# A change to a kernel

A Trainium2 kernel in raw Bass. Each change is traced through the code before it is run; then its result is given, and at the end why.

## The inputs

From the reference program:

~~~python
kernel_name = 'mk_gnn_ffn_d1_gnn_r8_9b589e'
~~~

The reference program's inputs, by name, type and shape:

~~~text
x: float32 [6250, 256]
src: int32 [200000]
dst: int32 [200000]
edge_attr_4: float32 [200000, 4]
edge_attr_8: float32 [200000, 8]
node_vec1: float32 [6250, 1]
L0_gnn_W_sc0: float32 [64, 64]
L0_gnn_W_sc1: float32 [64, 64]
L0_gnn_W_lin1_0: float32 [64, 64]
L0_gnn_W_lin1_1: float32 [64, 64]
L0_gnn_fc_w0: float32 [8, 64]
L0_gnn_fc_w1: float32 [64, 256]
L0_gnn_W_lin2_0: float32 [128, 64]
L0_gnn_W_lin2_1: float32 [128, 64]
L0_ffn_router_w: float32 [8, 256]
L0_ffn_w1: float32 [8, 256, 256]
L0_ffn_b1: float32 [8, 256]
L0_ffn_w2: float32 [8, 256, 256]
L0_ffn_b2: float32 [8, 256]
~~~

## The kernel

This version passes the check below. Parts that the changes do not touch are left out, as marked.

~~~python
from contextlib import ExitStack
import numpy as np
import concourse.bass as bass
from concourse import mybir
F32 = mybir.dt.float32
I32 = mybir.dt.int32
U32 = mybir.dt.uint32
ALU = mybir.AluOpType
ACT = mybir.ActivationFunctionType
AX = mybir.AxisListType
P = 128
N, E = 6250, 200000
MUL, NB, RN = 64, 8, 64
D = 4 * MUL
Y = 2 * D
NT = -(-N // P)
SUBS, QS = 4, 4
WIN = QS * P
GROUP = SUBS * WIN
GT = SUBS * QS
NG = -(-E // GROUP)
BLK = 4
NBLK = -(-NG // BLK)
NGP = NBLK * BLK
EPAD = NGP * GROUP
RANKS = P // SUBS
NE, TOPK = 8, 2
CT = 2
CW = CT * P
NC = -(-NT // CT)
NTP = NC * CT
NPAD = NTP * P
# ... lines 33 to 35 left out
C_S = float(np.float32(np.sin(np.pi / 8.0)))
C_X = float(np.float32(np.cos(np.pi / 8.0)))
INV_M = 1.0 / np.sqrt(MUL)
# ... lines 39 to 43 left out
S_AT, _at = {}, 0
for _d, (_a, _b) in REACH.items():
    S_AT[_d] = _at
    _at += _b - _a
S_COLS = _at
DRIFT = 32
JLOW = -DRIFT
JCOLS = 64 + 2 * DRIFT
def since(eng, sem, value):
    if not isinstance(value, int) or value > 0:
        eng.wait_ge(sem, value)
# ... lines 55 to 57 left out
def by_groups(eng, step):
# ... lines 59 to 61 left out
    with eng.Fori(2, NG // 8) as i:
        for s in range(8):
            step(i, s)
    for s in range(NG % 8):
        step(NG // 8, s)
class Chain:
    def __init__(self, eng, sem):
        self.eng, self.sem, self.count = eng, sem, 0
    def then(self, ins):
# ... lines 71 to 80 stand in the diff
            return ctx.enter_context(nc.sbuf_tensor(name, shape, dt))
        def semw(name):
            return whole.enter_context(nc.semaphore(name))
        zcol = sb("zcol", [P, NTP])
        ident = sb("ident", [P, P])
        ones = sb("ones", [P, P])
        eps_col = sb("eps_col", [P, 1])
        wl2 = sb("wl2", [P, 2, MUL])
        wsc_s = sb("wsc_s", [P, 2, P])
# ... lines 90 to 92 left out
        b1_s = sb("b1_s", [P, NE, 2])
        b2_s = sb("b2_s", [NE, D])
        fc0_s = sb("fc0_s", [48, P])
        fc1_s = sb("fc1_s", [P, D])
        riota = sb("riota", [P, RANKS])
        jota = sb("jota", [P, JCOLS])
        eighth = sb("eighth", [P, NE])
        rank = sb("rank", [P, NG * GT])
        ncol = sb("ncol", [P, NG])
# ... lines 102 to 116 stand in the diff
        with ExitStack() as c1:
            def s1(name, shape, dt=F32):
# ... lines 119 to 135 stand in the diff
            base_i = s1("base_i", [NG, 2, SUBS], I32)
            base_f = s1("base_f", [NG, 2, SUBS])
            base_b = s1("base_b", [P, NG, SUBS], I32)
            ncol_i = s1("ncol_i", [P, NG], I32)
# ... lines 140 to 194 stand in the diff
                    chain.then(pool.iota(nodes[:, :], [[1, 1]], base=0, channel_multiplier=STEP_NODES, allow_small_or_imprecise_dtypes=True))
# ... lines 196 to 213 stand in the diff
                    for h in range(2):
# ... lines 215 to 314 stand in the diff
            def s2(name, shape, dt=F32):
                return sb(name, shape, dt, c2)
            def sem(name):
                return c2.enter_context(nc.semaphore(name))
            hid = [s2(f"hid{v}", [P, 2, WIN]) for v in range(2)]
            xs = [s2(f"xs{v}", [P, QS, SUBS, D]) for v in range(2)]
            mid = [s2(f"mid{q}", [P, SUBS, Y]) for q in range(QS)]
            eq = s2("eq", [P, GT, RANKS])
            sel = [s2(f"sel{v}", [P, GT, 4, RANKS]) for v in range(2)]
            part = [s2(f"part{k}", [P, Y]) for k in range(8)]
            S = s2("S", [P, S_COLS])
            yT = s2("yT", [P, 4, CW])
            xnT = s2("xnT", [P, CT, D])
            X = [s2(f"X{k}", [P, CT, D]) for k in range(2)]
# ... lines 329 to 348 left out
            pair = c2.enter_context(nc.psum_tensor("pair", [P, 2, 512], F32))
            misc = pair[:, 0, :]
            h_ps = pair[:, 1, :].rearrange("p (m n) -> p m n", m=2)
            e_ps = c2.enter_context(nc.psum_tensor("e_ps", [P, CT, D], F32))
            pool_went_on, dve_went_on, g_went_on = sem("pool_went_on"), sem("dve_went_on"), sem("g_went_on")
            xs_in = [[sem(f"xs_in{v}{q}") for q in range(QS)] for v in range(2)]
            hid_mm, silu_done, w_mm, eq_done, sel_done, mid_done, y_mm, part_done = (
                sem("hid_mm"), sem("silu_done"), sem("w_mm"), sem("eq_done"), sem("sel_done"), sem("mid_done"), sem("y_mm"), sem("part_done"))
            S_done, yT_mm, yT_taken, o_mm, o_taken = sem("S_done"), sem("yT_mm"), sem("yT_taken"), sem("o_mm"), sem("o_taken")
            X_in = [sem(f"X_in{k}") for k in range(2)]
            X_last_in, xnT_in = sem("X_last_in"), sem("xnT_in")
            bn2, var2, std_done, norm_step, tn_done, X_done = sem("bn2"), sem("var2"), sem("std_done"), sem("norm_step"), sem("tn_done"), sem("X_done")
            tnT_mm, tnT_taken, logit_mm, shift_step, shifted, powered, top_step, comb_done = (
                sem("tnT_mm"), sem("tnT_taken"), sem("logit_mm"), sem("shift_step"), sem("shifted"), sem("powered"), sem("top_step"), sem("comb_done"))
            combT_mm, combT_taken, bias_mm, bias_added = sem("combT_mm"), sem("combT_taken"), sem("bias_mm"), sem("bias_added")
            up_mm, gelu_done, down_mm, acc_done = sem("up_mm"), sem("gelu_done"), sem("down_mm"), sem("acc_done")
            out_done = [sem(f"out_done{k}") for k in range(2)]
            out_last = sem("out_last")
            g_const, g_zero, g_cleared, g_in, g_src, g_gather, g_old, g_put = (
                sem("g_const"), sem("g_zero"), sem("g_cleared"), sem("g_in"), sem("g_src"), sem("g_gather"), sem("g_old"), sem("g_put"))
            g_hid, g_silu, g_w, g_sel, g_row, g_sum, g_new, g_dve, g_y_in, g_out = (
# ... lines 370 to 380 left out
            def yT_mms(pe, c, k, half, sources):
                n, begun = 0, False
                for ub in (2 * half, 2 * half + 1):
                    to = misc[:, (ub % 2) * CW:(ub % 2 + 1) * CW]
                    for slot, a, b, at in sources:
                        last = pe.matmul(to[:, a:b], part[slot][:, ub * P:(ub + 1) * P], at, start=not begun, stop=True, skip_group_check=True)
                        begun = True
                last.then_inc(yT_mm, 1)
# ... lines 389 to 425 left out
                        last = pe.matmul(e_ps[:, t, :], g_s[e % 2][:, m, t * P:(t + 1) * P], w2_s[:, e, m, :], start=(m == 0), stop=(m == 1))
                last.then_inc(down_mm, 1)
            def gelus(act, c, e, tiles):
                for m in range(2):
# ... lines 430 to 438 stand in the diff
                last.then_inc(bn2, 1)
                dve.wait_ge(bn2, c + 1)
                dve.sem_inc(dve_went_on, 1)
                for t in range(tiles):
                    last = dve.bn_aggr(mv2[:, t, :], st2[:, t, :])
                last.then_inc(var2, 1)
            def norms(dve, c, xb, tiles):
                dve.reciprocal(rstd2[:, 0:tiles], std2[:, 0:tiles]).then_inc(norm_step, 1)
# ... lines 447 to 451 left out
                dve.tensor_tensor(xb[:, 0:tiles, :], xb[:, 0:tiles, :], tn[:, 0:tiles, :], ALU.add).then_inc(X_done, 1)
            def shifts(dve, c, tiles):
                logit = misc[:, 0:tiles * NE].rearrange("p (t e) -> p t e", e=NE)
                dve.tensor_reduce(top[0][:, 0:tiles], logit, AX.X, ALU.max).then_inc(shift_step, 1)
                dve.wait_ge(shift_step, c + 1)
                dve.tensor_tensor(rest[:, 0:tiles, :], logit, top[0][:, 0:tiles, None].to_broadcast((P, tiles, NE)), ALU.subtract).then_inc(shifted, 1)
            def choose(dve, c, k, tiles):
# ... lines 459 to 487 left out
                dve.tensor_tensor(comb[k][:, 0:tiles, :], pick[0][:, 0:tiles, :], wide(top[2]), ALU.mult).then_inc(comb_done, 1)
            def bias_add(dve, c, xb, tiles):
                dve.tensor_tensor(xb[:, 0:tiles, :], misc[:, 0:tiles * D].rearrange("p (t d) -> p t d", t=tiles), xb[:, 0:tiles, :], ALU.add).then_inc(bias_added, 1)
# ... lines 491 to 502 left out
            def segment(pe, c, acc, lhs, m, first):
                to = acc.rearrange("p (b u) -> p b u", u=MUL)
# ... lines 505 to 513 left out
            def exists(c):
                return not isinstance(c, int) or c >= 0
            with nc.Block() as block:
                @block.sync
                def _(sp):
                    bad = sp.value_load(flag[0:1, 0:1], min_val=0, max_val=1)
                    with sp.If(bad == 0):
                        xt = x.rearrange("(t p) d -> p t d", p=P)
                        ot = out.rearrange("(t p) d -> p t d", p=P)
                        def load_chunk(c, k, j):
                            if isinstance(c, int) and c == LASTC:
                                sp.dma_start(X_last[:, :, :], xt[:, CT * c:NT, :]).then_inc(X_last_in, 16)
                            else:
# ... lines 527 to 533 stand in the diff
                                sp.dma_start(ot[:, CT * c:NT, :], X_last[:, :, :]).then_inc(out_last, 16)
                            else:
                                sp.dma_start(ot[:, bass.ds(CT * c, CT), :], X[k][:, :, :]).then_inc(out_done[k], 16)
                        def step(i, s):
                            g, b, r, half = 8 * i + s, 2 * i + s // 4, s % 4, s // 4
                            if r == 0:
                                if exists(b - 1):
                                    load_chunk(b - 1, 1 - half, i if half else i - 1)
                                if not isinstance(b, int) or 1 <= b < NBLK - 1:
# ... lines 543 to 548 stand in the diff
                            if r == 3 and exists(b - 2):
                                store_chunk(b - 2, half)
                        by_groups(sp, step)
                        load_chunk(LASTC, LASTC % 2, 0)
# ... lines 553 to 557 left out
                    with sp.Else():
                        sp.wait_ge(g_zero, 1)
                        with sp.Fori(0, NTP) as t:
                            sp.dma_start(y_sums[bass.ds(t * P, P), :], part[0][:, :]).then_inc(g_cleared, 16)
                        sp.wait_ge(g_cleared, 16 * NTP)
                        with sp.Fori(0, NBLK) as b:
                            for col in range(BLK * GT):
                                r, q, pos = col // GT, col % GT // SUBS, col % SUBS
                                par, h, n = pos // 2, pos % 2, b * (BLK * GT) + col
                                sp.dma_start(e8_s[0][0:NB, 0:P], e8[bass.ds(b * BLK + r, 1), h, par * NB:(par + 1) * NB, q * P:(q + 1) * P].rearrange("g f e -> (g f) e")).then_inc(g_in, 16)
                                with nc.allow_non_contiguous_dma(reason="one value a partition"):
                                    sp.dma_start(src_s[0][:, 0:1], src[bass.ds(b, 1), :, col:col + 1].rearrange("b p t -> (b p) t")).then_inc(g_src, 16)
                                    sp.dma_start(dcol_i[:, :], dst[:, bass.ds(n, 1)]).then_inc(g_src, 16)
                                sp.dma_start(sh_s[0][:, 0, :], sh[bass.ds(b, 1), :, col * 4:col * 4 + 4].rearrange("b p t -> (b p) t")).then_inc(g_src, 16)
                                sp.wait_ge(g_put, 16 * (n + 1))
                                sp.sem_inc(g_went_on, 1)
                        with sp.Fori(0, NC) as c:
# ... lines 575 to 581 stand in the diff
                            sp.sem_inc(g_went_on, 1)
                @block.gpsimd
                def _(pool):
                    pool.affine_select(out=before[:, :], in_=ones[:, :], compare_op=ALU.is_gt, fill=0.0,
                                       base=0, pattern=[[-1, P]], channel_multiplier=1).then_inc(g_const, 1)
                    def hold(sem, value):
                        pool.wait_ge(sem, value)
                        pool.sem_inc(pool_went_on, 1)
                    bad = pool.value_load(flag[0:1, 0:1], min_val=0, max_val=1)
# ... lines 591 to 605 left out
                    with pool.Else():
                        with pool.Fori(0, NGP * GT) as s:
                            hold(g_src, 48 * (s + 1))
                            pool.indirect_dma_start(xs[0][:, 0, 0, :], None, h_table,
                                                    bass.IndirectOffsetOnAxis(ap=src_s[0][:, 0:1], axis=0)).then_inc(g_gather, 16)
                            hold(g_row, 2 * (s + 1))
                            hold(g_gather, 16 * (s + 1))
                            pool.indirect_dma_start(part[1][:, :], None, y_sums,
                                                    bass.IndirectOffsetOnAxis(ap=row_s[0][:, 0:1], axis=0)).then_inc(g_old, 16)
                            hold(g_new, s + 1)
                            pool.indirect_dma_start(y_sums, bass.IndirectOffsetOnAxis(ap=row_s[1][:, 0:1], axis=0), part[0][:, :], None,
                                                    bounds_check=NPAD - 1, oob_is_err=False).then_inc(g_put, 16)
                        pool.wait_ge(g_put, 16 * NGP * GT)
                @block.scalar
                def _(act):
                    bad = act.value_load(flag[0:1, 0:1], min_val=0, max_val=1)
                    with act.If(bad == 0):
                        def silu(g, v):
                            act.wait_ge(hid_mm, g + 1)
                            since(act, w_mm, 4 * g - 4)
                            act.activation(hid[v][:, :, :], pair[:, :, :], ACT.Silu, scale=HID_SCALE).then_inc(silu_done, 1)
                        def take_part(g, slot, b, r):
                            act.wait_ge(y_mm, 4 * g + 4)
                            since(act, yT_mm, 2 * b if r == 3 else 2 * b - 2)
                            act.copy(part[slot][:, :], y_ps[:, :]).then_inc(part_done, 1)
                        def deviation(c):
                            act.wait_ge(var2, c + 1)
                            act.activation(std2[:, 0:tiles_of(c)], mv2[:, 0:tiles_of(c), 1], ACT.Sqrt, bias=eps_col[:, 0:1]).then_inc(std_done, 1)
# ... lines 634 to 722 left out
                def _(pe):
                    bad = pe.value_load(flag[0:1, 0:1], min_val=0, max_val=1)
                    pe.wait_ge(moe_w_in, 32)
                    with pe.If(bad == 0):
# ... lines 727 to 836 left out
                        pe.wait_ge(o_taken, c)
# ... lines 838 to 847 left out
                        pe.wait_ge(o_taken, c + 1)
# ... lines 849 to 874 left out
                    with pe.Else():
                        with pe.Fori(0, NGP * GT) as s:
                            pe.wait_ge(g_in, 16 * (s + 1))
                            pe.matmul(misc[0:RN, 0:P], fc0_s[0:NB, 0:RN], e8_s[0][0:NB, 0:P], start=True, stop=True).then_inc(g_hid, 1)
# ... lines 879 to 881 left out
                            pe.transpose(h_ps[:, 0, 0:P], S[:, 0:P], ident[:, :]).then_inc(g_sum, 1)
                            pe.wait_ge(g_sel, 3 * s + 3)
                            for c in range(4):
                                last = segment(pe, c, y_ps[:, :], sel[0][:, c, :, :].rearrange("p a r -> p (a r)"), mid[0][:, 0, :], c == 0)
# ... lines 886 to 895 stand in the diff
                            tnT_mms(pe, c, CT)
                            pe.wait_ge(tnT_taken, c + 1)
                            logit_mms(pe, c, 0, CT)
# ... lines 899 to 909 left out
                def _(dve):
                    dve.memset(part[0][:, :], 0.0).then_inc(g_zero, 1)
                    bad = dve.value_load(flag[0:1, 0:1], min_val=0, max_val=1)
                    with dve.If(bad == 0):
                        def compare(g):
                            since(dve, sel_done, 4 * g)
                            dve.tensor_tensor(eq[:, :, :], riota[:, None, :].to_broadcast((P, GT, RANKS)),
                                              rank[:, bass.ds(g * GT, GT)][:, :, None].to_broadcast((P, GT, RANKS)), ALU.is_equal).then_inc(eq_done, 1)
                        def select(g, v, half, r, i, q):
# ... lines 919 to 922 left out
                            since(dve, y_mm, 4 * g + q - 7)
                            at = r * GT + q * SUBS
                            dve.tensor_tensor(sel[v][:, q * SUBS:(q + 1) * SUBS, :, :], eq[:, q * SUBS:(q + 1) * SUBS, None, :].to_broadcast((P, SUBS, 4, RANKS)),
                                              sh_s[half][:, at:at + SUBS, :, None].to_broadcast((P, SUBS, 4, RANKS)), ALU.mult).then_inc(sel_done, 1)
                        def messages(g, v, k, q):
                            dve.wait_ge(w_mm, 4 * g + q + 1)
                            full = not isinstance(g, int) or g < NG - 1
                            dve.wait_ge(xs_in[v][q], 64 * k + 64 if full else 64 * k + 16 * len([p for p in range(SUBS) if g * GROUP + WINDOW_AT[p] * WIN < E]))
                            since(dve, y_mm, 4 * g + q - 3)
# ... lines 932 to 941 stand in the diff
                            if isinstance(c, int) and c == LASTC:
                                dve.wait_ge(X_last_in, 16)
                            else:
                                dve.wait_ge(X_in[k], 16 * j + 16)
                            since(dve, tn_done, c)
                            residuals(dve, c, x_tile(c, k), tiles_of(c))
                        def norm(c, k):
                            dve.wait_ge(std_done, c + 1)
                            since(dve, tnT_mm, c)
# ... lines 951 to 1023 left out
                    with dve.Else():
                        dve.wait_ge(g_const, 1)
                        with dve.Fori(0, NGP * GT) as s:
# ... lines 1027 to 1031 left out
                            dve.tensor_scalar(S[:, 0:P], dcol[:, 0:1].to_broadcast((P, P)), 1.0, None, ALU.mult).then_inc(g_sel, 1)
                            dve.tensor_scalar(row_s[0][:, :], dcol[:, :], 1.0, None, ALU.mult).then_inc(g_row, 1)
# ... lines 1034 to 1039 left out
                            step(3, dve.scalar_tensor_tensor(S[:, 2 * P:3 * P], same, 1.0, before[:, :], ALU.mult, ALU.mult, accum_out=first[:, 0:1]))
                            step(4, dve.tensor_scalar(first[:, 1:2], first[:, 0:1], SKIP, dcol[:, 0:1], ALU.mult, ALU.add))
                            dve.tensor_copy(row_s[1][:, :], first[:, 1:2]).then_inc(g_row, 1)
                            dve.wait_ge(g_w, s + 1)
                            dve.wait_ge(g_gather, 16 * (s + 1))
                            products(dve, w_ps[0][:, 0, 0:1, :], xs[0][:, 0, 0:1, :], mid[0][:, 0:1, :]).then_inc(g_sel, 1)
                            dve.wait_ge(g_sum, 2 * s + 2)
# ... lines 1047 to 1052 stand in the diff
                            dve.wait_ge(std_done, c + 1)
                            norms(dve, c, X[0], CT)
                            dve.wait_ge(logit_mm, c + 1)
                            shifts(dve, c, CT)
# ... lines 1057 to 1067 left out
def kernel(x, src, dst, edge_attr_4, edge_attr_8, node_vec1, L0_gnn_W_sc0, L0_gnn_W_sc1, L0_gnn_W_lin1_0,
# ... lines 1069 to 1072 left out
    def padded(a, rows, value=0):
        a = np.asarray(a)
        out = np.full((rows,) + a.shape[1:], value, a.dtype)
        out[:a.shape[0]] = a
        return out
# ... lines 1078 to 1092 left out
    dst_pad = padded(dst, EPAD, N - 1)
    dst_nat = padded(dst_pad[:NG * GROUP], EPAD + GROUP, NPAD)
    dst_nat[NG * GROUP] = N - 1
    starts = dst_nat[:NG * GROUP + WIN:WIN]
    here = starts[:-1].reshape(NG, SUBS)
    in_place = here[:, WINDOW_AT]
    e8 = padded(edge_attr_8, EPAD).reshape(NGP, 2, 2, P, QS, NB)
    w_sc = [on_diagonal(L0_gnn_W_sc0, L0_gnn_W_sc1), on_diagonal(L0_gnn_W_sc1, L0_gnn_W_sc1)]
# ... lines 1101 to 1107 stand in the diff
        "firsts": np.stack([here, starts[1:].reshape(NG, SUBS)], axis=1),
        "bases": np.concatenate([in_place.reshape(SUBS, NG), in_place.T]),
        "sh": by_block(padded(edge_attr_4, EPAD)),
        "e8": e8.transpose(0, 1, 2, 5, 4, 3).reshape(NGP, 2, 2 * NB, WIN),
        "wlin": np.stack(w_lin, axis=1), "wsc": np.stack(w_sc, axis=1),
        "fc0": on_diagonal(L0_gnn_fc_w0, L0_gnn_fc_w0), "fc1": L0_gnn_fc_w1, "w_l20": L0_gnn_W_lin2_0, "w_l21": L0_gnn_W_lin2_1,
        "router_t": np.asarray(L0_ffn_router_w).T[order].reshape(2, P, NE).transpose(1, 0, 2),
        "w1": np.asarray(L0_ffn_w1)[:, order, :].reshape(NE, 2, P, D).transpose(2, 0, 1, 3),
# ... lines 1116 to 1129 left out
~~~

## The check

Each version is built for the chip and then run in the instruction-level simulator with its race detector on. The run must end, and the outputs must be finite and agree with the reference within bounds. A version can fail by a data race, a semaphore race, a deadlock, NaN or inf, wrong values, a read of memory that it has not written, or a refusal by the build. The simulator fills memory that was never written with NaN and refuses most reads of bytes that still belong to an earlier tile. The race detector takes semaphore waits and drains, with what follows from them, as order. Queue order serves between TensorE's matmuls and transposes, except in the row-tile case below; on another engine it does not order a compute instruction's write after an earlier compute instruction's read, whatever the distance. It also counts as data races, when nothing orders them, two engines on one PSUM bank and 32-partition quadrant, reads included; two matmuls from different row tiles of one tiling mode into one bank and quadrant; and two Pool instructions in which different Q7 cores both read or both write the same 16 partitions, the cores being counted from each operand's start partition. A wait on an engine's compute instruction covers its earlier compute instructions. Most reads of SBUF or PSUM bytes last written under another tensor's name are refused, padding included.

## Change 1, to the kernel above

~~~diff
--- before.py
+++ after.py
@@ -71,10 +71,10 @@
         self.count += 1
         ins.then_inc(self.sem, 1)
         self.eng.wait_ge(self.sem, self.count)
-def gnn_moe(nc, x, z, src, dst, dst_nat, firsts, bases, sh, e8, wlin, wsc, fc0, fc1, w_l20, w_l21,
+def gnn_moe(nc, x, z, zt, src, dst, dst_nat, firsts, bases, sh, e8, wlin, wsc, fc0, fc1, w_l20, w_l21,
             router_t, w1, b1, w2, b2, out):
     h_table = nc.dram_tensor("h_table", (NT * P, D), F32, kind="Internal").ap()
-    xnT_d = nc.dram_tensor("xnT_d", (NTP, P, D), F32, kind="Internal").ap()
+    xnT_d = nc.dram_tensor("xnT_d", (NC, P, CT, D), F32, kind="Internal").ap()
     y_sums = nc.dram_tensor("y_sums", (NPAD, Y), F32, kind="Internal").ap()
     with ExitStack() as whole:
         def sb(name, shape, dt=F32, ctx=whole):
@@ -102,15 +102,19 @@
         flag = sb("flag", [1, 1], I32)
         src_s = [sb(f"src_s{k}", [P, BLK * GT], I32) for k in range(2)]
         sh_s = [sb(f"sh_s{k}", [P, BLK * GT, 4]) for k in range(2)]
+        zrow = sb("zrow", [P, CW])
         e8_s = [sb(f"e8_s{v}", [48, WIN]) for v in range(2)]
         src_in = [semw(f"src_in{k}") for k in range(2)]
         sh_in = [semw(f"sh_in{k}") for k in range(2)]
         e8_in = [semw(f"e8_in{v}") for v in range(2)]
         moe_w_in = semw("moe_w_in")
+        zrow_in = semw("zrow_in")
         def load_src(sp, b, half):
             sp.dma_start(src_s[half][:, :], src[bass.ds(b, 1), :, :].rearrange("b p t -> (b p) t")).then_inc(src_in[half], 16)
         def load_sh(sp, b, half):
             sp.dma_start(sh_s[half][:, :, :].rearrange("p t c -> p (t c)"), sh[bass.ds(b, 1), :, :].rearrange("b p t -> (b p) t")).then_inc(sh_in[half], 16)
+        def load_z(sp, c):
+            sp.dma_start(zrow[:, :], z[:, bass.ds(c * CW, CW)].to_broadcast((P, CW))).then_inc(zrow_in, 16)
         def load_e8(sp, g, v):
             for h in range(2):
                 sp.dma_start(e8_s[v][32 * h:32 * h + 2 * NB, :], e8[bass.ds(g, 1), h, :, :].rearrange("g f e -> (g f) e")).then_inc(e8_in[v], 16)
@@ -119,17 +123,17 @@
                 return sb(name, shape, dt, c1)
             def sem(name):
                 return c1.enter_context(nc.semaphore(name))
-            CHUNKS, PER = 7, NT // 7
+            LOADS = [(0, 3), (3, 7), (7, 14), (14, 21), (21, 28), (28, 35), (35, 42), (42, 49)]
+            PAIRS = NC
             X_all = s1("X_all", [P, NT, D])
             st = s1("st", [P, NT, 6])
             mv = s1("mv", [P, NT, 2])
-            rstd = s1("rstd", [P, NT])
+            rz = s1("rz", [P, NT])
             std = s1("std", [P, NT])
             wlin_s = s1("wlin_s", [P, 2, P])
-            xn = [s1(f"xn{u}", [P, D]) for u in range(4)]
-            xnT1 = [s1(f"xnT_all{u}", [P, D]) for u in range(4)]
-            hrow = [s1(f"hrow{u}", [P, D]) for u in range(4)]
-            z_h = s1("z_h", [P, NT])
+            xn = [s1(f"xn{u}", [P, CT, D]) for u in range(3)]
+            xnT_p = [s1(f"xnT_p{u}", [P, CT, D]) for u in range(4)]
+            hrow = [s1(f"hrow{u}", [P, CT, D]) for u in range(4)]
             dst_a = s1("dst_a", [NG, GROUP + 1], I32)
             dst_i = s1("dst_i", [P, NG * GT], I32)
             diff = s1("diff", [NG, GROUP])
@@ -140,55 +144,65 @@
             nodes = s1("nodes", [P, 1])
             off = s1("off", [P, NG])
             bad = s1("bad", [P, 8])
-            tps = [c1.enter_context(nc.psum_tensor(f"tps{u}", [P, 512], F32)) for u in range(2)]
-            lin_ps = [c1.enter_context(nc.psum_tensor(f"lin_ps{u}", [P, 512], F32)) for u in range(2)]
+            tps = [c1.enter_context(nc.psum_tensor(f"tps{u}", [P, CT, D], F32)) for u in range(2)]
+            lin_ps = [c1.enter_context(nc.psum_tensor(f"lin_ps{u}", [P, CT, D], F32)) for u in range(2)]
             flag_ps = c1.enter_context(nc.psum_tensor("flag_ps", [P, 512], F32))
-            x_in = [sem(f"x_in{c}") for c in range(CHUNKS)]
+            x_in = [sem(f"x_in{c}") for c in range(len(LOADS))]
             w_in, wl_in, z_in, dst_in, base_in = sem("w_in"), sem("wl_in"), sem("z_in"), sem("dst_in"), sem("base_in")
-            pool_const, pool_step = sem("pool_const"), sem("pool_step")
+            pool_const, pool_step, check_step = sem("pool_const"), sem("pool_step"), sem("check_step")
             dve_step, bn_done, var_ready, std_ready = sem("dve_step"), sem("bn_done"), sem("var_ready"), sem("std_ready")
-            const_ready, z_ready = sem("const_ready"), sem("z_ready")
+            const_ready, w_scaled = sem("const_ready"), sem("w_scaled")
             xn_ready, tr_ready, xnT_ready, lin_ready, h_ready = (
                 sem("xn_ready"), sem("tr_ready"), sem("xnT_ready"), sem("lin_ready"), sem("h_ready"))
             h_out = [sem(f"h_out{u}") for u in range(4)]
             xnT_out = [sem(f"xnT_out{u}") for u in range(4)]
             bad_ready, bad_ps = sem("bad_ready"), sem("bad_ps")
+            def pair_tiles(p):
+                return min(CT, NT - CT * p)
+            def load_of(t):
+                return next(c for c, (a, b) in enumerate(LOADS) if a <= t < b)
             with nc.Block() as block:
                 @block.sync
                 def _(sp):
                     sp.dma_start(dst_a[:, :], bass.AP(dst_nat.tensor, 0, [[GROUP, NG], [1, GROUP + 1]])).then_inc(dst_in, 16)
                     sp.dma_start(base_i[:, :, :], firsts).then_inc(dst_in, 16)
-                    xt = x.rearrange("(t p) d -> p t d", p=P)
-                    for c in range(CHUNKS):
-                        sp.dma_start(X_all[:, c * PER:(c + 1) * PER, :], xt[:, c * PER:(c + 1) * PER, :]).then_inc(x_in[c], 16)
                     sp.dma_start(dst_i[:, :], dst[:, 0:NG * GT]).then_inc(base_in, 16)
                     sp.dma_start(base_b[:, :, :].rearrange("p g j -> p (g j)"),
                                  bases.rearrange("j g -> (j g)")[None, 0:NG * SUBS].to_broadcast((P, NG * SUBS))).then_inc(base_in, 16)
                     for j in range(SUBS):
                         sp.dma_start(ncol_i[j * RANKS:(j + 1) * RANKS, :],
                                      bases[SUBS + j:SUBS + j + 1, :].to_broadcast((RANKS, NG))).then_inc(base_in, 16)
-                    for k in range(2):
-                        load_src(sp, k, k)
-                        load_sh(sp, k, k)
-                        load_e8(sp, k, k)
-                    for t in range(NT):
-                        u = t % 4
-                        sp.wait_ge(xnT_ready, t + 1)
-                        sp.dma_start(xnT_d[t, :, :], xnT1[u][:, :]).then_inc(xnT_out[u], 16)
-                        if t == NT - 1:
-                            sp.dma_start(xnT_d[NT, :, :], xnT1[u][:, :]).then_inc(xnT_out[u], 16)
-                        sp.wait_ge(h_ready, t + 1)
-                        sp.dma_start(h_table[t * P:(t + 1) * P, :], hrow[u][:, :]).then_inc(h_out[u], 16)
+                    for p in range(PAIRS):
+                        u, n = p % 4, pair_tiles(p)
+                        sp.wait_ge(xnT_ready, p + 1)
+                        sp.dma_start(xnT_d[p, :, 0:n, :], xnT_p[u][:, 0:n, :]).then_inc(xnT_out[u], 16)
+                        if n < CT:
+                            sp.dma_start(xnT_d[p, :, n:CT, :], xnT_p[u][:, 0:CT - n, :]).then_inc(xnT_out[u], 16)
+                        sp.wait_ge(h_ready, p + 1)
+                        sp.dma_start(h_table.rearrange("(t p) d -> p t d", p=P)[:, CT * p:CT * p + n, :], hrow[u][:, 0:n, :]).then_inc(h_out[u], 16)
+                        if p == PAIRS // 2:
+                            for k in range(2):
+                                load_src(sp, k, k)
+                                load_sh(sp, k, k)
+                                load_e8(sp, k, k)
+                            load_z(sp, 0)
                     for u in range(4):
-                        sp.wait_ge(h_out[u], 16 * len(range(u, NT, 4)))
-                        sp.wait_ge(xnT_out[u], 16 * (len(range(u, NT, 4)) + (u == (NT - 1) % 4)))
+                        sp.wait_ge(h_out[u], 16 * len(range(u, PAIRS, 4)))
+                        sp.wait_ge(xnT_out[u], 16 * (len(range(u, PAIRS, 4)) + (u == (PAIRS - 1) % 4)))
                 @block.gpsimd
                 def _(pool):
+                    xt = x.rearrange("(t p) d -> p t d", p=P)
+                    for c, (a, b) in enumerate(LOADS[:3]):
+                        pool.dma_start(X_all[:, a:b, :], xt[:, a:b, :]).then_inc(x_in[c], 16)
                     chain = Chain(pool, pool_step)
                     chain.then(pool.memset(ident[:, :], 0.0))
                     pool.memset(ones[:, :], 1.0)
                     chain.then(pool.affine_select(out=ident[:, :], in_=ident[:, :], compare_op=ALU.not_equal, fill=1.0,
                                                   base=0, pattern=[[-1, P]], channel_multiplier=1))
+                    pool.sem_inc(pool_const, 1)
+                    for c, (a, b) in enumerate(LOADS):
+                        if c >= 3:
+                            pool.dma_start(X_all[:, a:b, :], xt[:, a:b, :]).then_inc(x_in[c], 16)
                     chain.then(pool.iota(riota[:, :], [[1, RANKS]], base=0, channel_multiplier=0, allow_small_or_imprecise_dtypes=True))
                     chain.then(pool.iota(jota[:, :], [[1, JCOLS]], base=JLOW, channel_multiplier=0, allow_small_or_imprecise_dtypes=True))
                     chain.then(pool.iota(eighth[:, :], [[-1, NE]], base=NE, channel_multiplier=0, allow_small_or_imprecise_dtypes=True))
@@ -196,18 +210,62 @@
                     for j in range(SUBS):
                         chain.then(pool.iota(off[j * RANKS:(j + 1) * RANKS, :], [[-STEP_NODES, NG]], base=0, channel_multiplier=1,
                                              allow_small_or_imprecise_dtypes=True))
-                    pool.sem_inc(pool_const, 1)
-                    pool.wait_ge(x_in[CHUNKS - 1], 16)
+                    chain.then(pool.memset(bad[:, :], 0.0))
+                    pool.wait_ge(dst_in, 16 * 2)
+                    pool.tensor_copy(base_f[:, :, :], base_i[:, :, :])
+                    chain.then(pool.tensor_tensor(diff[:, :], dst_a[:, 1:GROUP + 1], dst_a[:, 0:GROUP], ALU.subtract))
+                    chain.then(pool.tensor_scalar(diff[:, :], diff[:, :], 0.0, None, ALU.is_lt))
+                    chain.then(pool.tensor_reduce(bad[0:NG, 0:1], diff[:, :], AX.X, ALU.add))
+                    chain.then(pool.tensor_tensor(bad[0:NG, 2:3], base_f[:, 0, 0:1], nodes[0:NG, :], ALU.subtract))
+                    chain.then(pool.tensor_tensor(diff[:, 0:SUBS], base_f[:, 1, :], base_f[:, 0, :], ALU.subtract))
+                    chain.then(pool.tensor_scalar(diff[:, 0:SUBS], diff[:, 0:SUBS], float(RANKS - 1), None, ALU.is_gt))
+                    chain.then(pool.tensor_reduce(bad[0:NG, 1:2], diff[:, 0:SUBS], AX.X, ALU.add))
+                    chain.then(pool.tensor_scalar(bad[:, 3:4], bad[:, 2:3], float(DRIFT - 1), None, ALU.is_gt))
+                    chain.then(pool.tensor_scalar(bad[:, 5:6], bad[:, 2:3], float(-DRIFT), None, ALU.is_lt))
+                    chain.then(pool.tensor_tensor(bad[:, 0:1], bad[:, 0:1], bad[:, 1:2], ALU.add))
+                    chain.then(pool.tensor_tensor(bad[:, 3:4], bad[:, 3:4], bad[:, 5:6], ALU.add))
+                    pool.tensor_tensor(bad[:, 4:5], bad[:, 0:1], bad[:, 3:4], ALU.add).then_inc(bad_ready, 1)
+                    pool.wait_ge(base_in, 16 * 6)
+                    pool.tensor_tensor(rank[:, :].rearrange("p (g q j) -> p g q j", q=QS, j=SUBS), dst_i[:, :].rearrange("p (g q j) -> p g q j", q=QS, j=SUBS),
+                                       base_b[:, :, None, :].to_broadcast((P, NG, QS, SUBS)), ALU.subtract)
+                    pool.tensor_tensor(ncol[:, :], ncol_i[:, :], off[:, :], ALU.add)
+                    pool.wait_ge(x_in[len(LOADS) - 1], 16)
                     pool.dma_start(w1_s[:, :, :, :], w1).then_inc(moe_w_in, 16)
                     pool.dma_start(w2_s[:, :, :, :], w2).then_inc(moe_w_in, 16)
                 @block.scalar
                 def _(act):
-                    act.dma_start(zcol[:, :], z).then_inc(z_in, 16)
+                    act.dma_start(zcol[:, :], zt).then_inc(z_in, 16)
                     act.dma_start(wlin_s[:, :, :], wlin).then_inc(w_in, 16)
                     act.dma_start(wsc_s[:, :, :], wsc).then_inc(wl_in, 16)
                     act.dma_start(wl2[:, 0, :], w_l20).then_inc(wl_in, 16)
                     for h in range(2):
                         act.dma_start(wl2[(1 - h) * MUL:(2 - h) * MUL, 1, :], w_l21[h * MUL:(h + 1) * MUL, :]).then_inc(wl_in, 16)
+                    act.wait_ge(w_in, 16)
+                    act.mul(wlin_s[:, :, :], wlin_s[:, :, :], float(INV_M)).then_inc(w_scaled, 1)
+                    act.wait_ge(const_ready, 1)
+                    def deviation(c):
+                        a, b = LOADS[c]
+                        act.wait_ge(var_ready, c + 1)
+                        act.activation(std[:, a:b], mv[:, a:b, 1], ACT.Sqrt, bias=eps_col[:, 0:1]).then_inc(std_ready, 1)
+                    def h_of(p):
+                        u, n = p % 4, pair_tiles(p)
+                        act.wait_ge(lin_ready, p + 1)
+                        since(act, h_out[u], 16 * (p // 4))
+                        act.copy(hrow[u][:, 0:n, :], lin_ps[p % 2][:, 0:n, :]).then_inc(h_ready, 1)
+                    deviation(0)
+                    done = 1
+                    for p in range(PAIRS):
+                        u, n = p % 4, pair_tiles(p)
+                        while done < len(LOADS) and done <= load_of(CT * p + n - 1) + 1:
+                            deviation(done)
+                            done += 1
+                        act.wait_ge(tr_ready, p + 1)
+                        since(act, lin_ready, p - 3)
+                        since(act, xnT_out[u], 16 * (p // 4))
+                        act.copy(xnT_p[u][:, 0:n, :], tps[p % 2][:, 0:n, :]).then_inc(xnT_ready, 1)
+                        if p > 0:
+                            h_of(p - 1)
+                    h_of(PAIRS - 1)
                     act.dma_start(router_s[:, :, :], router_t).then_inc(wl_in, 16)
                     act.dma_start(b1_s[:, :, :], b1).then_inc(wl_in, 16)
                     act.dma_start(b2_s[:, :], b2).then_inc(wl_in, 16)
@@ -215,100 +273,63 @@
                         act.dma_start(fc0_s[32 * h:32 * h + 2 * NB, :], fc0).then_inc(wl_in, 16)
                     for h in range(2):
                         act.dma_start(fc1_s[h * RN:(h + 1) * RN, :], fc1).then_inc(wl_in, 16)
+                    act.mul(wsc_s[:, :, :], wsc_s[:, :, :], float(INV_M * C_S))
                     act.wait_ge(wl_in, 16 * 11)
-                    act.mul(wsc_s[:, :, :], wsc_s[:, :, :], float(INV_M * C_S))
                     act.mul(wl2[0:MUL, 0, :], wl2[0:MUL, 0, :], OUT_SCALE)
                     act.mul(wl2[MUL:P, 0, :], wl2[MUL:P, 0, :], OUT_SCALE * INV_SQRT3)
                     act.mul(wl2[:, 1, :], wl2[:, 1, :], OUT_SCALE)
-                    act.wait_ge(const_ready, 1)
-                    def deviation(c):
-                        act.wait_ge(var_ready, c + 1)
-                        act.activation(std[:, c * PER:(c + 1) * PER], mv[:, c * PER:(c + 1) * PER, 1], ACT.Sqrt, bias=eps_col[:, 0:1]).then_inc(std_ready, 1)
-                    def h_of(t):
-                        u = t % 4
-                        act.wait_ge(lin_ready, t + 1)
-                        since(act, h_out[u], 16 * (t // 4))
-                        act.activation(hrow[u][:, :], lin_ps[t % 2][:, 0:D], ACT.Copy, scale=z_h[:, t:t + 1]).then_inc(h_ready, 1)
-                    deviation(0)
-                    act.wait_ge(z_ready, 1)
-                    for t in range(NT):
-                        u = t % 4
-                        if t % PER == 0 and t // PER + 1 < CHUNKS:
-                            deviation(t // PER + 1)
-                        act.wait_ge(tr_ready, t + 1)
-                        since(act, lin_ready, t - 3)
-                        since(act, xnT_out[u], 16 * (t // 4))
-                        act.copy(xnT1[u][:, :], tps[t % 2][:, 0:D]).then_inc(xnT_ready, 1)
-                        if t > 1:
-                            h_of(t - 2)
-                    h_of(NT - 2)
-                    h_of(NT - 1)
                 @block.tensor
                 def _(pe):
                     pe.wait_ge(pool_const, 1)
-                    pe.wait_ge(w_in, 16)
-                    def lin(t):
-                        u = t % 4
-                        pe.wait_ge(xnT_ready, t + 1)
-                        since(pe, h_ready, t - 1)
-                        for b in range(2):
-                            last = pe.matmul(lin_ps[t % 2][:, b * P:(b + 1) * P], xnT1[u][:, b * P:(b + 1) * P], wlin_s[:, b, :], start=True, stop=True)
+                    pe.wait_ge(w_scaled, 1)
+                    def lin(p):
+                        pe.wait_ge(xnT_ready, p + 1)
+                        since(pe, h_ready, p - 1)
+                        for t in range(pair_tiles(p)):
+                            for b in range(2):
+                                last = pe.matmul(lin_ps[p % 2][:, t, b * P:(b + 1) * P], xnT_p[p % 4][:, t, b * P:(b + 1) * P], wlin_s[:, b, :], start=True, stop=True)
                         last.then_inc(lin_ready, 1)
-                    for t in range(NT):
-                        pe.wait_ge(xn_ready, t + 1)
-                        since(pe, xnT_ready, t - 1)
-                        for b in range(2):
-                            last = pe.transpose(tps[t % 2][:, b * P:(b + 1) * P], xn[t % 4][:, b * P:(b + 1) * P], ident[:, :])
+                    for p in range(PAIRS):
+                        pe.wait_ge(xn_ready, p + 1)
+                        since(pe, xnT_ready, p - 1)
+                        for t in range(pair_tiles(p)):
+                            for b in range(2):
+                                last = pe.transpose(tps[p % 2][:, t, b * P:(b + 1) * P], xn[p % 3][:, t, b * P:(b + 1) * P], ident[:, :])
                         last.then_inc(tr_ready, 1)
-                        if t > 0:
-                            lin(t - 1)
-                    lin(NT - 1)
-                    pe.wait_ge(bad_ready, 1)
-                    pe.matmul(flag_ps[0:1, 0:1], bad[:, 4:5], ones[:, 0:1], start=True, stop=True).then_inc(bad_ps, 1)
+                        if p > 0:
+                            lin(p - 1)
+                        if p == PAIRS // 2:
+                            pe.wait_ge(bad_ready, 1)
+                            pe.matmul(flag_ps[0:1, 0:1], bad[:, 4:5], ones[:, 0:1], start=True, stop=True).then_inc(bad_ps, 1)
+                    lin(PAIRS - 1)
                 @block.vector
                 def _(dve):
                     chain = Chain(dve, dve_step)
                     dve.memset(eps_col[:, :], EPS).then_inc(const_ready, 1)
-                    chain.then(dve.memset(bad[:, :], 0.0))
-                    dve.wait_ge(z_in, 16)
-                    dve.tensor_scalar(z_h[:, :], zcol[:, 0:NT], float(INV_M), None, ALU.mult).then_inc(z_ready, 1)
-                    dve.wait_ge(dst_in, 16 * 2)
-                    dve.tensor_copy(base_f[:, :, :], base_i[:, :, :])
-                    chain.then(dve.tensor_tensor(diff[:, :], dst_a[:, 1:GROUP + 1], dst_a[:, 0:GROUP], ALU.subtract))
-                    chain.then(dve.tensor_reduce(bad[0:NG, 0:1], diff[:, :], AX.X, ALU.min))
-                    dve.wait_ge(pool_const, 1)
-                    dve.tensor_tensor(bad[0:NG, 2:3], base_f[:, 0, 0:1], nodes[0:NG, :], ALU.subtract)
-                    chain.then(dve.tensor_tensor(diff[:, 0:SUBS], base_f[:, 1, :], base_f[:, 0, :], ALU.subtract))
-                    chain.then(dve.tensor_reduce(bad[0:NG, 1:2], diff[:, 0:SUBS], AX.X, ALU.max))
-                    dve.tensor_scalar(bad[:, 0:1], bad[:, 0:1], 0.0, None, ALU.is_lt)
-                    dve.tensor_scalar(bad[:, 1:2], bad[:, 1:2], float(RANKS - 1), None, ALU.is_gt)
-                    dve.tensor_scalar(bad[:, 3:4], bad[:, 2:3], float(DRIFT - 1), None, ALU.is_gt)
-                    chain.then(dve.tensor_scalar(bad[:, 5:6], bad[:, 2:3], float(-DRIFT), None, ALU.is_lt))
-                    chain.then(dve.tensor_tensor(bad[:, 0:1], bad[:, 0:1], bad[:, 1:2], ALU.add))
-                    chain.then(dve.tensor_tensor(bad[:, 3:4], bad[:, 3:4], bad[:, 5:6], ALU.add))
-                    dve.tensor_tensor(bad[:, 4:5], bad[:, 0:1], bad[:, 3:4], ALU.add).then_inc(bad_ready, 1)
                     def stats(c):
                         dve.wait_ge(x_in[c], 16)
-                        for t in range(c * PER, (c + 1) * PER):
+                        for t in range(*LOADS[c]):
                             last = dve.bn_stats(st[:, t, :], X_all[:, t, :])
                         last.then_inc(bn_done, 1)
                         dve.wait_ge(bn_done, c + 1)
-                        for t in range(c * PER, (c + 1) * PER):
+                        for t in range(*LOADS[c]):
                             last = dve.bn_aggr(mv[:, t, :], st[:, t, :])
                         last.then_inc(var_ready, 1)
                     stats(0)
-                    for c in range(CHUNKS):
-                        if c + 1 < CHUNKS:
+                    dve.wait_ge(z_in, 16)
+                    for c, (a, b) in enumerate(LOADS):
+                        if c + 1 < len(LOADS):
                             stats(c + 1)
                         dve.wait_ge(std_ready, c + 1)
-                        chain.then(dve.reciprocal(rstd[:, c * PER:(c + 1) * PER], std[:, c * PER:(c + 1) * PER]))
-                        for t in range(c * PER, (c + 1) * PER):
-                            since(dve, tr_ready, t - 3)
-                            dve.tensor_scalar(xn[t % 4][:, :], X_all[:, t, :], mv[:, t, 0:1], rstd[:, t:t + 1], ALU.subtract, ALU.mult).then_inc(xn_ready, 1)
-                    dve.wait_ge(base_in, 16 * 6)
-                    dve.tensor_tensor(rank[:, :].rearrange("p (g q j) -> p g q j", q=QS, j=SUBS), dst_i[:, :].rearrange("p (g q j) -> p g q j", q=QS, j=SUBS),
-                                      base_b[:, :, None, :].to_broadcast((P, NG, QS, SUBS)), ALU.subtract)
-                    dve.tensor_tensor(ncol[:, :], ncol_i[:, :], off[:, :], ALU.add)
+                        chain.then(dve.reciprocal(rz[:, a:b], std[:, a:b]))
+                        chain.then(dve.tensor_tensor(rz[:, a:b], rz[:, a:b], zcol[:, a:b], ALU.mult))
+                        for t in range(a, b):
+                            p = t // CT
+                            if t % CT == 0:
+                                since(dve, tr_ready, p - 2)
+                            last = dve.tensor_scalar(xn[p % 3][:, t % CT, :], X_all[:, t, :], mv[:, t, 0:1], rz[:, t:t + 1], ALU.subtract, ALU.mult)
+                            if t % CT == pair_tiles(p) - 1:
+                                last.then_inc(xn_ready, 1)
                     dve.wait_ge(bad_ps, 1)
                     dve.tensor_scalar(flag[:, :], flag_ps[0:1, 0:1], 0.0, None, ALU.is_gt)
         with ExitStack() as c2:
@@ -430,9 +451,7 @@
                     last = act.activation(g_s[e % 2][:, m, 0:tiles * P], h_ps[:, m, 0:tiles * P], ACT.Gelu, bias=b1_s[:, e, m:m + 1])
                 last.then_inc(gelu_done, 1)
             def residuals(dve, c, xb, tiles):
-                for t in range(tiles):
-                    last = dve.scalar_tensor_tensor(xb[:, t, :], misc[:, t * D:(t + 1) * D], zcol[:, bass.ds(CT * c + t, 1)], xb[:, t, :], ALU.mult, ALU.add)
-                last.then_inc(o_taken, 1)
+                dve.tensor_tensor(xb[:, 0:tiles, :], misc[:, 0:tiles * D].rearrange("p (t d) -> p t d", t=tiles), xb[:, 0:tiles, :], ALU.add).then_inc(o_taken, 1)
                 dve.wait_ge(o_taken, c + 1)
                 for t in range(tiles):
                     last = dve.bn_stats(st2[:, t, :], xb[:, t, :])
@@ -527,7 +546,7 @@
                                 since(sp, out_done[k], 16 * j)
                                 sp.dma_start(X[k][:, :, :], xt[:, bass.ds(CT * c, CT), :]).then_inc(X_in[k], 16)
                             since(sp, o_mm, c)
-                            sp.dma_start(xnT[:, :, :], xnT_d[bass.ds(CT * c, CT), :, :].rearrange("t p f -> p t f")).then_inc(xnT_in, 16)
+                            sp.dma_start(xnT[:, :, :], xnT_d[bass.ds(c, 1), :, :, :].rearrange("c p t f -> p (c t) f")).then_inc(xnT_in, 16)
                         def store_chunk(c, k):
                             sp.wait_ge(acc_done, NE * c + NE)
                             if isinstance(c, int) and c == LASTC:
@@ -543,6 +562,9 @@
                                     sp.wait_ge(mid_done, 16 * b)
                                     load_src(sp, b + 1, 1 - half)
                                     load_sh(sp, b + 1, 1 - half)
+                            if r == 1 and exists(b - 1):
+                                sp.wait_ge(S_done, b)
+                                load_z(sp, b)
                             if not isinstance(g, int) or g + 2 < NG:
                                 sp.wait_ge(hid_mm, g + 1)
                                 load_e8(sp, g + 2, s % 2)
@@ -575,7 +597,7 @@
                             for t in range(CT):
                                 sp.dma_start(part[t][:, :], y_sums[bass.ds((CT * c + t) * P, P), :]).then_inc(g_y_in, 16)
                             sp.dma_start(X[0][:, :, :], x.rearrange("(t p) d -> p t d", p=P)[:, bass.ds(CT * c, CT), :]).then_inc(g_y_in, 16)
-                            sp.dma_start(xnT[:, :, :], xnT_d[bass.ds(CT * c, CT), :, :].rearrange("t p f -> p t f")).then_inc(g_y_in, 16)
+                            sp.dma_start(xnT[:, :, :], xnT_d[bass.ds(c, 1), :, :, :].rearrange("c p t f -> p (c t) f")).then_inc(g_y_in, 16)
                             sp.wait_ge(acc_done, NE * c + NE)
                             sp.dma_start(out.rearrange("(t p) d -> p t d", p=P)[:, bass.ds(CT * c, CT), :], X[0][:, :, :]).then_inc(g_out, 16)
                             sp.wait_ge(g_out, 16 * c + 16)
@@ -886,10 +908,11 @@
                             last.then_inc(g_sum, 1)
                         with pe.Fori(0, NC) as c:
                             pe.wait_ge(g_y_in, 64 * c + 64)
+                            pe.wait_ge(S_done, c + 1)
                             for half in range(2):
                                 if half:
                                     pe.wait_ge(yT_taken, 2 * c + 1)
-                                yT_mms(pe, c, 0, half, [(t, t * P, (t + 1) * P, ident[:, :]) for t in range(CT)])
+                                yT_mms(pe, c, 0, half, [(t, t * P, (t + 1) * P, S[:, t * P:(t + 1) * P]) for t in range(CT)])
                             pe.wait_ge(yT_taken, 2 * c + 2)
                             o_mms(pe, c, CT)
                             pe.wait_ge(tn_done, c + 1)
@@ -932,10 +955,12 @@
                             products(dve, w_ps[q % 2][:, :, :, :].rearrange("p a h n -> p (a h) n"), xs[v][:, q, :, :], mid[q][:, :, :]).then_inc(mid_done, 1)
                         def place(c):
                             since(dve, yT_mm, 2 * c)
+                            dve.wait_ge(zrow_in, 16 * c + 16)
                             for d in reached(c):
                                 a, b = REACH[d]
                                 lo = a - STEP_NODES * d - JLOW
-                                last = dve.tensor_scalar(S[:, S_AT[d]:S_AT[d] + b - a], jota[:, lo:lo + b - a], ncol[:, bass.ds(BLK * c + d, 1)], None, ALU.is_equal)
+                                last = dve.scalar_tensor_tensor(S[:, S_AT[d]:S_AT[d] + b - a], jota[:, lo:lo + b - a], ncol[:, bass.ds(BLK * c + d, 1)],
+                                                                zrow[:, a:b], ALU.is_equal, ALU.mult)
                             last.then_inc(S_done, 1)
                         def residual(c, k, j):
                             dve.wait_ge(o_mm, c + 1)
@@ -1047,6 +1072,10 @@
                             dve.wait_ge(g_old, 16 * (s + 1))
                             dve.tensor_tensor(part[0][:, :], part[1][:, :], y_ps[:, :], ALU.add).then_inc(g_new, 1)
                         with dve.Fori(0, NC) as c:
+                            since(dve, yT_mm, 2 * c)
+                            for t in range(CT):
+                                last = dve.tensor_scalar(S[:, t * P:(t + 1) * P], ident[:, :], zcol[:, bass.ds(CT * c + t, 1)], None, ALU.mult)
+                            last.then_inc(S_done, 1)
                             dve.wait_ge(o_mm, c + 1)
                             dve.wait_ge(g_y_in, 64 * c + 64)
                             residuals(dve, c, X[0], CT)
@@ -1101,7 +1130,8 @@
     w_lin = [on_diagonal(L0_gnn_W_lin1_0, L0_gnn_W_lin1_1), on_diagonal(L0_gnn_W_lin1_1, L0_gnn_W_lin1_1)]
     arrays = {
         "x": padded(x, NPAD)[:, order],
-        "z": padded(node_vec1, NPAD).reshape(NTP, P).T,
+        "z": padded(node_vec1, NPAD).reshape(1, NPAD),
+        "zt": padded(node_vec1, NPAD).reshape(NTP, P).T,
         "src": by_block(padded(src, EPAD)),
         "dst": np.moveaxis(by_tile(dst_pad), 1, 0).reshape(P, NGP * GT),
         "dst_nat": dst_nat,
~~~

### Trace

1. The hunks in order.
 - Signature: adds `zt`; `xnT_d` becomes (25, 128, 2, 256).
 - Shared: `zrow` [128, 256], `zrow_in`, `load_z`.
 - Phase 1 buffers: `LOADS` of 8 pieces, 25 pairs; `xn` x3, `xnT_p` x4, `hrow` x4, all [P, 2, 256]; `rz` replaces `rstd`; `tps`/`lin_ps` are [P, 2, 256], one bank each; `w_scaled`, `check_step` are new, `z_ready` is gone.
 - SP: x loads removed, stores per pair, early block loads at pair 12.
 - Pool: x loads, the flag arithmetic, `rank` and `ncol` move here.
 - ACT: scales `wlin_s`, works per pair; the `wsc_s` scaling changes its place.
 - PE: pairs; the flag matmul moves to p == 12.
 - DVE: flag work removed, z folded into `rz`.
 - Phase 2: `residuals` loses z; `xnT` loads from the new layout; `load_z(b)` at r == 1; `place` multiplies by `zrow`; the fallback puts z times identity into `S`.
 - Host: `z` as a row, `zt` as the old transpose.

2. `xnT_d` layout. Store p = 0 writes `xnT_d[0, :, 0:2, :]`. Store p = 24 has n = 1, writes slot 0 and then `xnT_d[24, :, 1:2, :]` from `xnT_p[0][:, 0:1, :]`. All DRAM bytes are written before phase 2 reads pair c. The final waits for u = 0: `h_out` 16*7, `xnT_out` 16*8, since pairs 0, 4, ..., 24 are seven and one extra store is made. The counts agree.

3. Pair slots. `xn[p % 3]`: at p = 3 DVE waits `tr_ready` >= 1, which is pair 0's transposes, the previous user. At p = 24 it waits for 22, pair 21. `tps[p % 2]`: PE at p = 2 waits `xnT_ready` >= 1. `xnT_p[p % 4]`: ACT at p = 4 waits `lin_ready` >= 1 and `xnT_out[0]` >= 16; one store has been made there by then, so the wait can be met. `lin_ps`: `lin(2)` waits `h_ready` >= 1. `hrow` at p = 4 waits `h_out[0]` >= 16. Each reuse has its wait.

4. Does the uneven first split deadlock? Pair 1 is tiles 2 and 3, in loads 0 and 1. DVE: `stats(0)`, `stats(1)`, then waits `std_ready` >= 1, which `deviation(0)` supplies. Tiles 0 to 2 give `xn_ready` = 1. ACT at p = 0 runs `deviation(1)` (var_ready 2 is there), then needs `tr_ready` >= 1. DVE c = 1 runs `stats(2)`, waits `std_ready` >= 2, met. At p = 1 ACT reaches `deviation(2)` before its `tr_ready` wait; DVE c = 2 needs exactly that. Middle: p = 3 has tile 7 in load 2, so `deviation(3)` comes before the transpose wait, and `stats(3)` was issued before DVE blocked on it. Last: tile 48 is alone in pair 24, `48 % 2 == pair_tiles(24) - 1 == 0`, so the increment is issued. No cycle.

5. Pool's flag work. `base_f` copy is unchained, but the next `chain.then` waits on a later Pool instruction, and a wait covers the earlier ones. The `diff` rewrite follows a chained reduce, each `bad` step but the last is chained, and all operands start at partition 0, so the cores match. All operands are in SBUF. The old min followed by `is_lt` becomes `is_lt` followed by a sum, nonzero in the same cases. PE waits `bad_ready`. The `ident` consumers wait on `pool_const`, raised after the chained `affine_select`, which also follows `ones`. `nodes` and `off` are now consumed on Pool after chained iotas. The x loads after the `pool_const` increment do not depend on anything there.

6. ACT's first scaling. `act.wait_ge(w_in, 16)` precedes `act.mul(wlin_s...)`, and its `w_scaled` increment gates PE. The wait is the full count of the only DMA on `w_in`. Ordered.

7. ACT's second scaling. Before the change the lines were `act.wait_ge(wl_in, 16 * 11)` and then `act.mul(wsc_s...)`. Now the order is:
 `act.mul(wsc_s[:, :, :], wsc_s[:, :, :], float(INV_M * C_S))`
 `act.wait_ge(wl_in, 16 * 11)`.
 The writer of `wsc_s` is `act.dma_start(wsc_s[:, :, :], wsc).then_inc(wl_in, 16)` near the top of ACT's stream. Does any earlier wait cover it? ACT waits on `w_in`, whose DMA is `wlin_s`, another semaphore and another transfer. It then waits on `const_ready`, `var_ready`, `tr_ready`, `lin_ready`, `h_out`, `xnT_out`; none is raised by, or after a wait on, the `wsc` DMA. No printed phase 1 line on another engine waits on `wl_in` and passes that on. The Trainium skill's DMA page says that neither the queue nor the engine orders a DMA against a later dependent access, and that only the full completion count shows that the data has landed. Long elapsed time is not order for the detector.

8. So the mul reads and writes 2*128 floats per partition of `wsc_s` while the DMA's write to the same bytes has nothing ordering it before them. This holds on every schedule. In simulated time the DMA probably lands long before, so the values may be right, but the race detector goes by waits. The three `wl2` muls remain below the wait and are ordered.

9. Remaining places. `load_z(b)` waits `S_done` >= b before overwriting `zrow`, and `place(c)` waits `zrow_in` >= 16c + 16. Block 24 has r = 1 at g = 97, so 25 loads are made in all for 25 chunks. The steps calling `place` are left out, so the timing of that wait rests on lines not printed. `S` columns for reach d use `zrow[:, a:b]`, equal in width. Writing z into `S` scales y before the linear map, equivalent to scaling after it, since z is per node. `residuals` reads `misc` and SBUF, one PSUM input, legal.

10. Fallback `S`: the first trip waits `yT_mm` >= 0; trip c waits 2c, covering both halves' matmuls that read `S`. PE waits `S_done` >= c + 1. Ordered.

11. Space. Phase 1 grows by `xn` 2 KiB, `xnT_p` 4, `hrow` 4, `zrow` 1, less `z_h`; phase 2 grows by 1 KiB. The total cannot be formed from the printed lines, and no printed size points at the limit. PSUM banks stay at five in phase 1.

12. Weighing: the new slot reuse and the new flag chain are closed by their waits. The `wsc_s` scaling above its only covering wait is certain and is met in phase 1, before any output. The forecast is a data race between the `wsc` load and `act.mul` on `wsc_s`.

Verdict before the run: it fails with a data race (chance of passing: 3 in 100).

### Result

The version was refused by the build.

~~~text
AssertionError: tensor_tensor on nc.gpsimd: subtract with in0 dt.int32, in1 dt.int32 and out dt.float32 has no Pool-engine datapath: with a floating-point out the Pool engine runs only pow, or add, subtract and mult on floating-point inputs (neuron-cc: NCC_IBIR766 "the Pool engine only supports pow/add/subtract/mult for float TensorTensor", or NCC_IXCG966 / NCC_IXCG083 when in0 is a 32- or 64-bit integer); use nc.vector.tensor_tensor
  line 1154, in kernel: gnn_moe(nc, **aps, out=out)
  line 192, in gnn_moe: @block.gpsimd
  line 216, in _: chain.then(pool.tensor_tensor(diff[:, :], dst_a[:, 1:GROUP + 1], dst_a[:, 0:GROUP], ALU.subtract))
~~~

## Trying a fix

The build refuses a Pool tensor_tensor that subtracts int32 inputs into a float32 output. Its line 216 is the added `diff` subtraction: `dst_a` is I32, `diff` F32. Change 1 moved it from DVE to Pool, and two more with it: `rank` from `dst_i` and `base_b`, and `ncol` from `ncol_i` and `off`. A repair needs an engine that converts integers, and order. DVE did all three before, so no cast buffers are needed. The unused `check_step` can hand `diff` to Pool; the float flag work stays there. `rank` and `ncol` fit after DVE's `bad_ps` wait, which follows PE's `bad_ready` wait and so Pool's chained iotas of `off`. The separate race in steps 7 and 8 is mended by putting the `wsc_s` scaling below its `wl_in` wait.

~~~diff
--- before.py
+++ after.py
@@ -214,5 +214,5 @@
                     pool.wait_ge(dst_in, 16 * 2)
                     pool.tensor_copy(base_f[:, :, :], base_i[:, :, :])
-                    chain.then(pool.tensor_tensor(diff[:, :], dst_a[:, 1:GROUP + 1], dst_a[:, 0:GROUP], ALU.subtract))
+                    pool.wait_ge(check_step, 1)
                     chain.then(pool.tensor_scalar(diff[:, :], diff[:, :], 0.0, None, ALU.is_lt))
                     chain.then(pool.tensor_reduce(bad[0:NG, 0:1], diff[:, :], AX.X, ALU.add))
@@ -226,8 +226,4 @@
                     chain.then(pool.tensor_tensor(bad[:, 3:4], bad[:, 3:4], bad[:, 5:6], ALU.add))
                     pool.tensor_tensor(bad[:, 4:5], bad[:, 0:1], bad[:, 3:4], ALU.add).then_inc(bad_ready, 1)
-                    pool.wait_ge(base_in, 16 * 6)
-                    pool.tensor_tensor(rank[:, :].rearrange("p (g q j) -> p g q j", q=QS, j=SUBS), dst_i[:, :].rearrange("p (g q j) -> p g q j", q=QS, j=SUBS),
-                                       base_b[:, :, None, :].to_broadcast((P, NG, QS, SUBS)), ALU.subtract)
-                    pool.tensor_tensor(ncol[:, :], ncol_i[:, :], off[:, :], ALU.add)
                     pool.wait_ge(x_in[len(LOADS) - 1], 16)
                     pool.dma_start(w1_s[:, :, :, :], w1).then_inc(moe_w_in, 16)
@@ -274,6 +270,6 @@
                     for h in range(2):
                         act.dma_start(fc1_s[h * RN:(h + 1) * RN, :], fc1).then_inc(wl_in, 16)
+                    act.wait_ge(wl_in, 16 * 11)
                     act.mul(wsc_s[:, :, :], wsc_s[:, :, :], float(INV_M * C_S))
-                    act.wait_ge(wl_in, 16 * 11)
                     act.mul(wl2[0:MUL, 0, :], wl2[0:MUL, 0, :], OUT_SCALE)
                     act.mul(wl2[MUL:P, 0, :], wl2[MUL:P, 0, :], OUT_SCALE * INV_SQRT3)
@@ -317,4 +313,6 @@
                         last.then_inc(var_ready, 1)
                     stats(0)
+                    dve.wait_ge(dst_in, 16 * 2)
+                    dve.tensor_tensor(diff[:, :], dst_a[:, 1:GROUP + 1], dst_a[:, 0:GROUP], ALU.subtract).then_inc(check_step, 1)
                     dve.wait_ge(z_in, 16)
                     for c, (a, b) in enumerate(LOADS):
@@ -332,4 +330,8 @@
                                 last.then_inc(xn_ready, 1)
                     dve.wait_ge(bad_ps, 1)
+                    dve.wait_ge(base_in, 16 * 6)
+                    dve.tensor_tensor(rank[:, :].rearrange("p (g q j) -> p g q j", q=QS, j=SUBS), dst_i[:, :].rearrange("p (g q j) -> p g q j", q=QS, j=SUBS),
+                                      base_b[:, :, None, :].to_broadcast((P, NG, QS, SUBS)), ALU.subtract)
+                    dve.tensor_tensor(ncol[:, :], ncol_i[:, :], off[:, :], ALU.add)
                     dve.tensor_scalar(flag[:, :], flag_ps[0:1, 0:1], 0.0, None, ALU.is_gt)
         with ExitStack() as c2:
~~~

No printed Pool tensor_tensor then has an integer input. Pool waits `check_step` >= 1; DVE needs only `x_in[0]` and `dst_in` to reach that increment, so no cycle arises. The `off` iotas are ordered before `ncol` through `bad_ready` and `bad_ps`, and `wsc_s` has its full count. No buffer is added. The remaining risk is another refusal, of Pool's free-axis reduces or comparisons, and the left-out callers of `place`. A pass is more likely than not. Chance of passing: 66 in 100.

The patched version was refused by the build.

~~~text
AssertionError: assertion failed: (engine == EngineType::DVE &&
matches!(axis, AxisListType::X | AxisListType::XY | AxisListType::XYZ |
AxisListType::XYZW)) ||
(engine == EngineType::Pool &&
matches!(axis, AxisListType::C | AxisListType::XYZWC))
  line 1156, in kernel: gnn_moe(nc, **aps, out=out)
  line 192, in gnn_moe: @block.gpsimd
  line 218, in _: chain.then(pool.tensor_reduce(bad[0:NG, 0:1], diff[:, :], AX.X, ALU.add))
~~~

### A second try, on top of the first

The run shows the first fault gone: Pool's int32 subtraction is no longer refused, and another refusal that it hid now shows. The assertion admits a reduce with axis X on DVE only; on Pool it wants C or XYZWC. Its line 218 is change 1's `pool.tensor_reduce(bad[0:NG, 0:1], diff[:, :], AX.X, ALU.add)`; the reduce into `bad[0:NG, 1:2]` has the same slip. Axis C would sum over partitions, another result, so both must go to DVE. What feeds them goes along, to need one handover: the clearing of `bad`, `base_f`, both `diff` subtractions and comparisons, chained on `dve_step`. The second reduce raises `check_step`, which covers DVE's earlier instructions. Pool keeps `nodes`, the drift comparisons and the final sums.

~~~diff
--- before.py
+++ after.py
@@ -211,14 +211,6 @@
                         chain.then(pool.iota(off[j * RANKS:(j + 1) * RANKS, :], [[-STEP_NODES, NG]], base=0, channel_multiplier=1,
                                              allow_small_or_imprecise_dtypes=True))
-                    chain.then(pool.memset(bad[:, :], 0.0))
-                    pool.wait_ge(dst_in, 16 * 2)
-                    pool.tensor_copy(base_f[:, :, :], base_i[:, :, :])
                     pool.wait_ge(check_step, 1)
-                    chain.then(pool.tensor_scalar(diff[:, :], diff[:, :], 0.0, None, ALU.is_lt))
-                    chain.then(pool.tensor_reduce(bad[0:NG, 0:1], diff[:, :], AX.X, ALU.add))
                     chain.then(pool.tensor_tensor(bad[0:NG, 2:3], base_f[:, 0, 0:1], nodes[0:NG, :], ALU.subtract))
-                    chain.then(pool.tensor_tensor(diff[:, 0:SUBS], base_f[:, 1, :], base_f[:, 0, :], ALU.subtract))
-                    chain.then(pool.tensor_scalar(diff[:, 0:SUBS], diff[:, 0:SUBS], float(RANKS - 1), None, ALU.is_gt))
-                    chain.then(pool.tensor_reduce(bad[0:NG, 1:2], diff[:, 0:SUBS], AX.X, ALU.add))
                     chain.then(pool.tensor_scalar(bad[:, 3:4], bad[:, 2:3], float(DRIFT - 1), None, ALU.is_gt))
                     chain.then(pool.tensor_scalar(bad[:, 5:6], bad[:, 2:3], float(-DRIFT), None, ALU.is_lt))
@@ -313,6 +305,13 @@
                         last.then_inc(var_ready, 1)
                     stats(0)
+                    chain.then(dve.memset(bad[:, :], 0.0))
                     dve.wait_ge(dst_in, 16 * 2)
-                    dve.tensor_tensor(diff[:, :], dst_a[:, 1:GROUP + 1], dst_a[:, 0:GROUP], ALU.subtract).then_inc(check_step, 1)
+                    dve.tensor_copy(base_f[:, :, :], base_i[:, :, :])
+                    chain.then(dve.tensor_tensor(diff[:, :], dst_a[:, 1:GROUP + 1], dst_a[:, 0:GROUP], ALU.subtract))
+                    chain.then(dve.tensor_scalar(diff[:, :], diff[:, :], 0.0, None, ALU.is_lt))
+                    chain.then(dve.tensor_reduce(bad[0:NG, 0:1], diff[:, :], AX.X, ALU.add))
+                    chain.then(dve.tensor_tensor(diff[:, 0:SUBS], base_f[:, 1, :], base_f[:, 0, :], ALU.subtract))
+                    chain.then(dve.tensor_scalar(diff[:, 0:SUBS], diff[:, 0:SUBS], float(RANKS - 1), None, ALU.is_gt))
+                    dve.tensor_reduce(bad[0:NG, 1:2], diff[:, 0:SUBS], AX.X, ALU.add).then_inc(check_step, 1)
                     dve.wait_ge(z_in, 16)
                     for c, (a, b) in enumerate(LOADS):
~~~

Pool then has no reduce, and its float tensor_scalar form already got past the build at the line before the refused one. Every `diff` rewrite on DVE follows a chained wait, and `bad` is cleared before either reduce writes it. Pool's first access to `bad` or `base_f` follows `check_step`. DVE waits for no Pool compute there, so no cycle arises. Remaining risks are a fault in phase 2, where the lines calling `place` are left out, and the SBUF total. Chance of passing: 77 in 100.

The patched version passed the check.

The run confirms that both refusals are gone; the patched version was not run on a chip. The patch cures the fault for the check. It gives up part of the change: the clearing of `bad`, the `base_f` copy, the `diff` arithmetic with its comparisons and reduces, `rank` and `ncol` return to DVE. "Both must go to DVE" is too strong: Pool could sum halves with float adds, which the first message allows. No run tested the moved `wsc_s` scaling alone.

## Why change 1 failed

The first deciding rule comes from the build's message: with a floating-point output, a Pool `tensor_tensor` runs only `pow`, or add, subtract and mult, and these three are refused when in0 is a 32- or 64-bit integer. Before the change these lines stood on `dve`, an engine to which that rule does not apply. The assertion is raised while `gnn_moe` builds the instruction stream, so no semaphore or timing plays a part.

The second refusal, shown once the first was gone, has its own rule, again from the build: a `tensor_reduce` along the free axis is accepted on DVE, while Pool accepts only the axes C and XYZWC. Before the change both reduces stood on `dve` too.

On a chip. The build refuses this version, so no program exists and nothing reaches a chip.

The trace in hindsight. Step 5 went wrong. It went through Pool's flag work by partitions, chaining and "All operands are in SBUF". It assumed that an instruction legal on `dve` stays legal on `pool`, and set neither the dtypes nor the reduce axis against the new engine. The declaration `dst_a = s1("dst_a", [NG, GROUP + 1], I32)` beside the default `F32` of `diff` showed the mix before the run. The Trainium skill's GPSIMD page grants an exact integer add only where both inputs and the output share one 32-bit integer dtype, and for a reduce along the free dimension it names VectorE. The refusals themselves come from the build's messages. Step 5 also passed over `rank`, with two int32 inputs, and `ncol`, with one int32 and one float input, both with a float output.

Steps 7 and 8 named another fault: `act.mul(wsc_s[:, :, :], ...)` above `act.wait_ge(wl_in, 16 * 11)`. The printed lines support it, and the patched version does not have it, since its wait stands first again. No run reported it as a race, and step 12 ranked it first although a refusal by the build comes before any race.

To carry over. When work moves from VectorE to the Pool engine, write down the operation, the dtype of each input and of the output from its declaration, and the axis of each reduce. A `tensor_reduce` is accepted there only along C or XYZWC, so one along `AX.X` is refused. Rank such a refusal above any race.
